# Reordering the stage 4 software pipeline (quantized feed-forward) across the Scalar, Vector and Tensor engine streams

A Trainium2 kernel in raw Bass, reviewed for correctness before it was run.

## The reference

~~~python
import numpy as np
import jax
import jax.numpy as jnp
def _softmax(x, axis=-1):
    return jax.nn.softmax(x, axis=axis)
def _gelu(x):
    return jax.nn.gelu(x, approximate=True)
def _silu(x):
    return jax.nn.silu(x)
def _sigmoid(x):
    return jax.nn.sigmoid(x)
def _layernorm(x, axis=-1, eps=1e-05):
    m = jnp.mean(x, axis=axis, keepdims=True)
    v = jnp.var(x, axis=axis, keepdims=True)
    return (x - m) / jnp.sqrt(v + eps)
def _scatter_add(tgt, idx, src, axis=0):
    return tgt.at[idx].add(src)
def _segment_sum(src, seg, n):
    return jax.ops.segment_sum(src, seg, n)
kernel_name = 'mk_xattn_ffn_d2_seqx_r4_e23bf9'
def setup_inputs(seed: int=0):
    np.random.seed(seed)
    _w = jnp.asarray
    def _rec_inputs():
        import jax
        import jax.numpy as jnp
        _rk = jax.random.key(seed)
        x = 7.22e-05 + 1 * jax.random.normal(jax.random.fold_in(_rk, 1), (32, 112, 256), jnp.float32)
        _lenS = 112 - jax.random.randint(jax.random.fold_in(_rk, 7), (32,), 0, max(1, 112 // 4) + 1, jnp.int32)
        _lenS2 = 375 - jax.random.randint(jax.random.fold_in(_rk, 8), (32,), 0, max(1, 375 // 4) + 1, jnp.int32)
        _ctx_1024P = jax.random.normal(jax.random.fold_in(_rk, 11), (32, 16, 256), jnp.float32)
        _ctx_1024c = jax.random.dirichlet(jax.random.fold_in(_rk, 511), 0.3 * jnp.ones((16,), jnp.float32), (32, 375))
        _ctx_1024t = jnp.einsum('bsk,bkd->bsd', _ctx_1024c, _ctx_1024P)
        _ctx_1024t = _ctx_1024t * jax.lax.rsqrt(jnp.mean(jnp.square(_ctx_1024t)) + 1e-12) * 0.953939
        ctx_1024 = 4.13588e-05 + 0.999923 * (_ctx_1024t + 0.3 * jax.random.normal(jax.random.fold_in(_rk, 611), (32, 375, 256), jnp.float32))
        return (x, ctx_1024)
    x, ctx_1024 = _rec_inputs()
    def _L0_xattn_setup():
        import jax, jax.numpy as jnp
        import numpy as np
        B, SQ, SK, D = (4, 512, 512, 256)
        key = jax.random.key(seed)
        ks = jax.random.split(key, 8)
        s = 1.0 / np.sqrt(D)
        return {'input_seq': jax.random.normal(ks[0], (B, SQ, D), jnp.float32), 'condition_seq': jax.random.normal(ks[1], (B, SK, D), jnp.float32), 'Wq': jax.random.normal(ks[2], (D, D), jnp.float32) * s, 'bq': jnp.zeros((D,), jnp.float32), 'Wk': jax.random.normal(ks[3], (D, D), jnp.float32) * s, 'bk': jnp.zeros((D,), jnp.float32), 'Wv': jax.random.normal(ks[4], (D, D), jnp.float32) * s, 'bv': jnp.zeros((D,), jnp.float32)}
    _L0_xattn_all = _L0_xattn_setup()
    _L0_xattn_in = {k: v for k, v in _L0_xattn_all.items() if k in ('Wq', 'bq', 'Wk', 'bk', 'Wv', 'bv')}
    del _L0_xattn_all
    def _L0_ffn_setup():
        import jax, jax.numpy as jnp
        import numpy as np
        GROUP = 16
        EPS = 1e-05
        def _dequant(q, scale):
            w = q.astype(jnp.float32) / 7.5 - 1.0
            return w * jnp.repeat(scale, GROUP, axis=1)
        def _qlora_linear(x, q, scale, bias, la, lb):
            w = _dequant(q, scale)
            base = jnp.einsum('btd,od->bto', x, w) + bias
            lora = jnp.einsum('btr,or->bto', jnp.einsum('btd,rd->btr', x, la), lb)
            return base + lora
        def _layernorm(x, g, b):
            mu = jnp.mean(x, axis=-1, keepdims=True)
            var = jnp.mean(jnp.square(x - mu), axis=-1, keepdims=True)
            return (x - mu) * jax.lax.rsqrt(var + EPS) * g + b
        key = jax.random.key(seed)
        ks = jax.random.split(key, 6)
        D, R, B, T = (256, 32, 8, 1024)
        x = jax.random.normal(ks[0], (B, T, D), dtype=jnp.float32)
        qweights = jax.random.randint(ks[1], (6, D, D), 0, 16, dtype=jnp.int32)
        scales = jax.random.uniform(ks[2], (6, D, D // GROUP), dtype=jnp.float32)
        biases = jax.random.normal(ks[3], (6, D), dtype=jnp.float32) * 0.02
        lora_a = jax.random.normal(ks[4], (6, R, D), dtype=jnp.float32) * 0.02
        lora_b = jax.random.normal(ks[5], (6, D, R), dtype=jnp.float32) * 0.02
        ln_gamma = jnp.ones((3, D), dtype=jnp.float32)
        ln_beta = jnp.zeros((3, D), dtype=jnp.float32)
        return {'x': x, 'qweights': qweights, 'scales': scales, 'biases': biases, 'lora_a': lora_a, 'lora_b': lora_b, 'ln_gamma': ln_gamma, 'ln_beta': ln_beta}
    _L0_ffn_all = _L0_ffn_setup()
    _L0_ffn_in = {k: v for k, v in _L0_ffn_all.items() if k in ('qweights', 'scales', 'biases', 'lora_a', 'lora_b', 'ln_gamma', 'ln_beta')}
    del _L0_ffn_all
    def _L1_xattn_setup():
        import jax, jax.numpy as jnp
        import numpy as np
        DIM = 256
        NUM_HEADS = 16
        HEAD_DIM = DIM // NUM_HEADS
        SCALE = HEAD_DIM ** (-0.5)
        key = jax.random.key(seed)
        k1, k2, k3, k4, k5, k6 = jax.random.split(key, 6)
        B, S, L = (4, 2048, 128)
        x = jax.random.normal(k1, (B, S, DIM), dtype=jnp.float32)
        latents = jax.random.normal(k2, (B, L, DIM), dtype=jnp.float32)
        w_q = jax.random.normal(k3, (DIM, DIM), dtype=jnp.float32) * DIM ** (-0.5)
        w_kv = jax.random.normal(k4, (2 * DIM, DIM), dtype=jnp.float32) * DIM ** (-0.5)
        w_out = jax.random.normal(k5, (DIM, DIM), dtype=jnp.float32) * DIM ** (-0.5)
        b_out = jax.random.normal(k6, (DIM,), dtype=jnp.float32) * 0.01
        return {'x': x, 'latents': latents, 'w_q': w_q, 'w_kv': w_kv, 'w_out': w_out, 'b_out': b_out}
    _L1_xattn_all = _L1_xattn_setup()
    _L1_xattn_in = {k: v for k, v in _L1_xattn_all.items() if k in ('w_q', 'w_kv', 'w_out', 'b_out')}
    del _L1_xattn_all
    def _L1_ffn_setup():
        import jax, jax.numpy as jnp
        import numpy as np
        EPS_NORM = 1e-08
        EPS_Q = 1e-05
        def rmsnorm(x, w):
            v = jnp.mean(jnp.square(x.astype(jnp.float32)), axis=-1, keepdims=True)
            x_hat = x * jax.lax.rsqrt(v + EPS_NORM)
            return (x_hat * w).astype(x.dtype)
        def activation_quant(x):
            scale = 127.0 / jnp.clip(jnp.max(jnp.abs(x), axis=-1, keepdims=True), EPS_Q, None)
            return jnp.clip(jnp.round(x * scale), -128, 127) / scale
        def weight_quant(w):
            scale = 1.0 / jnp.clip(jnp.mean(jnp.abs(w)), EPS_Q, None)
            return jnp.clip(jnp.round(w * scale), -1, 1) / scale
        def bitlinear(x, norm_w, w):
            x_norm = rmsnorm(x, norm_w)
            x_q = x_norm + jax.lax.stop_gradient(activation_quant(x_norm) - x_norm)
            w_q = w + jax.lax.stop_gradient(weight_quant(w) - w)
            return jnp.einsum('bsd,hd->bsh', x_q, w_q)
        key = jax.random.key(seed)
        k1, k2, k3 = jax.random.split(key, 3)
        dim, hidden = (256, 1024)
        return {'x': jax.random.normal(k1, (4, 512, dim), dtype=jnp.float32), 'norm1_w': jnp.ones((dim,), jnp.float32), 'w1': jax.random.normal(k2, (hidden, dim), jnp.float32) * 0.02, 'act_scale': jnp.ones((1,), jnp.float32), 'act_bias': jnp.zeros((1,), jnp.float32), 'norm2_w': jnp.ones((hidden,), jnp.float32), 'w2': jax.random.normal(k3, (dim, hidden), jnp.float32) * 0.02}
    _L1_ffn_all = _L1_ffn_setup()
    _L1_ffn_in = {k: v for k, v in _L1_ffn_all.items() if k in ('norm1_w', 'w1', 'act_scale', 'act_bias', 'norm2_w', 'w2')}
    del _L1_ffn_all
    return {'x': x, 'ctx_1024': ctx_1024, 'L0_xattn_Wq': _L0_xattn_in['Wq'], 'L0_xattn_bq': _L0_xattn_in['bq'], 'L0_xattn_Wk': _L0_xattn_in['Wk'], 'L0_xattn_bk': _L0_xattn_in['bk'], 'L0_xattn_Wv': _L0_xattn_in['Wv'], 'L0_xattn_bv': _L0_xattn_in['bv'], 'L0_ffn_qweights': _L0_ffn_in['qweights'], 'L0_ffn_scales': _L0_ffn_in['scales'], 'L0_ffn_biases': _L0_ffn_in['biases'], 'L0_ffn_lora_a': _L0_ffn_in['lora_a'], 'L0_ffn_lora_b': _L0_ffn_in['lora_b'], 'L0_ffn_ln_gamma': _L0_ffn_in['ln_gamma'], 'L0_ffn_ln_beta': _L0_ffn_in['ln_beta'], 'L1_xattn_w_q': _L1_xattn_in['w_q'], 'L1_xattn_w_kv': _L1_xattn_in['w_kv'], 'L1_xattn_w_out': _L1_xattn_in['w_out'], 'L1_xattn_b_out': _L1_xattn_in['b_out'], 'L1_ffn_norm1_w': _L1_ffn_in['norm1_w'], 'L1_ffn_w1': _L1_ffn_in['w1'], 'L1_ffn_act_scale': _L1_ffn_in['act_scale'], 'L1_ffn_act_bias': _L1_ffn_in['act_bias'], 'L1_ffn_norm2_w': _L1_ffn_in['norm2_w'], 'L1_ffn_w2': _L1_ffn_in['w2']}
def reference(x, ctx_1024, L0_xattn_Wq, L0_xattn_bq, L0_xattn_Wk, L0_xattn_bk, L0_xattn_Wv, L0_xattn_bv, L0_ffn_qweights, L0_ffn_scales, L0_ffn_biases, L0_ffn_lora_a, L0_ffn_lora_b, L0_ffn_ln_gamma, L0_ffn_ln_beta, L1_xattn_w_q, L1_xattn_w_kv, L1_xattn_w_out, L1_xattn_b_out, L1_ffn_norm1_w, L1_ffn_w1, L1_ffn_act_scale, L1_ffn_act_bias, L1_ffn_norm2_w, L1_ffn_w2):
    import jax
    import jax.numpy as jnp
    def _L0_xattn_ref(input_seq, condition_seq, Wq, bq, Wk, bk, Wv, bv):
        import jax, jax.numpy as jnp
        import numpy as np
        B, SQ, SK, D = (4, 512, 512, 256)
        q = jnp.einsum('bsd,ed->bse', input_seq, Wq) + bq
        k = jnp.einsum('btd,ed->bte', condition_seq, Wk) + bk
        v = jnp.einsum('btd,ed->bte', condition_seq, Wv) + bv
        scores = jnp.einsum('bse,bte->bst', q, k)
        attn = jax.nn.softmax(scores, axis=-1)
        attended = jnp.einsum('bst,bte->bse', attn, v)
        return attended
    def _L0_ffn_ref(x, qweights, scales, biases, lora_a, lora_b, ln_gamma, ln_beta):
        import jax, jax.numpy as jnp
        import numpy as np
        GROUP = 16
        EPS = 1e-05
        def _dequant(q, scale):
            w = q.astype(jnp.float32) / 7.5 - 1.0
            return w * jnp.repeat(scale, GROUP, axis=1)
        def _qlora_linear(x, q, scale, bias, la, lb):
            w = _dequant(q, scale)
            base = jnp.einsum('btd,od->bto', x, w) + bias
            lora = jnp.einsum('btr,or->bto', jnp.einsum('btd,rd->btr', x, la), lb)
            return base + lora
        def _layernorm(x, g, b):
            mu = jnp.mean(x, axis=-1, keepdims=True)
            var = jnp.mean(jnp.square(x - mu), axis=-1, keepdims=True)
            return (x - mu) * jax.lax.rsqrt(var + EPS) * g + b
        h = x
        for blk in range(3):
            i0, i1 = (2 * blk, 2 * blk + 1)
            y = _qlora_linear(h, qweights[i0], scales[i0], biases[i0], lora_a[i0], lora_b[i0])
            y = _layernorm(y, ln_gamma[blk], ln_beta[blk])
            y = jax.nn.gelu(y, approximate=False)
            y = _qlora_linear(y, qweights[i1], scales[i1], biases[i1], lora_a[i1], lora_b[i1])
            h = y + h
        return h
    def _L1_xattn_ref(x, latents, w_q, w_kv, w_out, b_out):
        import jax, jax.numpy as jnp
        import numpy as np
        DIM = 256
        NUM_HEADS = 16
        HEAD_DIM = DIM // NUM_HEADS
        SCALE = HEAD_DIM ** (-0.5)
        B, L, _ = latents.shape
        S = x.shape[1]
        q = latents @ w_q.T
        kv = x @ w_kv.T
        k, v = jnp.split(kv, 2, axis=-1)
        q = q.reshape(B, L, NUM_HEADS, HEAD_DIM)
        k = k.reshape(B, S, NUM_HEADS, HEAD_DIM)
        v = v.reshape(B, S, NUM_HEADS, HEAD_DIM)
        attn = jnp.einsum('blhd,bshd->bhls', q, k) * SCALE
        attn = jax.nn.softmax(attn, axis=-1)
        out = jnp.einsum('bhls,bshd->blhd', attn, v)
        out = out.reshape(B, L, DIM)
        return out @ w_out.T + b_out
    def _L1_ffn_ref(x, norm1_w, w1, act_scale, act_bias, norm2_w, w2):
        import jax, jax.numpy as jnp
        import numpy as np
        EPS_NORM = 1e-08
        EPS_Q = 1e-05
        def rmsnorm(x, w):
            v = jnp.mean(jnp.square(x.astype(jnp.float32)), axis=-1, keepdims=True)
            x_hat = x * jax.lax.rsqrt(v + EPS_NORM)
            return (x_hat * w).astype(x.dtype)
        def activation_quant(x):
            scale = 127.0 / jnp.clip(jnp.max(jnp.abs(x), axis=-1, keepdims=True), EPS_Q, None)
            return jnp.clip(jnp.round(x * scale), -128, 127) / scale
        def weight_quant(w):
            scale = 1.0 / jnp.clip(jnp.mean(jnp.abs(w)), EPS_Q, None)
            return jnp.clip(jnp.round(w * scale), -1, 1) / scale
        def bitlinear(x, norm_w, w):
            x_norm = rmsnorm(x, norm_w)
            x_q = x_norm + jax.lax.stop_gradient(activation_quant(x_norm) - x_norm)
            w_q = w + jax.lax.stop_gradient(weight_quant(w) - w)
            return jnp.einsum('bsd,hd->bsh', x_q, w_q)
        h = bitlinear(x, norm1_w, w1)
        h = act_scale * jnp.square(jax.nn.relu(h)) + act_bias
        y = bitlinear(h, norm2_w, w2)
        return y
    x = x + _L0_xattn_ref(_layernorm(x, axis=-1), ctx_1024, L0_xattn_Wq, L0_xattn_bq, L0_xattn_Wk, L0_xattn_bk, L0_xattn_Wv, L0_xattn_bv)
    x = x + _L0_ffn_ref(_layernorm(x, axis=-1), L0_ffn_qweights, L0_ffn_scales, L0_ffn_biases, L0_ffn_lora_a, L0_ffn_lora_b, L0_ffn_ln_gamma, L0_ffn_ln_beta)
    x = x + _L1_xattn_ref(ctx_1024, _layernorm(x, axis=-1), L1_xattn_w_q, L1_xattn_w_kv, L1_xattn_w_out, L1_xattn_b_out)
    x = x + _L1_ffn_ref(_layernorm(x, axis=-1), L1_ffn_norm1_w, L1_ffn_w1, L1_ffn_act_scale, L1_ffn_act_bias, L1_ffn_norm2_w, L1_ffn_w2)
    return x
_drawn_inputs = setup_inputs
def setup_inputs(seed=0):
    import zlib
    import numpy as np
    out = dict(_drawn_inputs(seed))
    spreads = {'L0_xattn_bq': (0.0, 0.1),
     'L0_xattn_bk': (0.0, 2.0),
     'L0_xattn_bv': (0.0, 0.1),
     'L0_ffn_ln_gamma': (1.0, 0.2),
     'L0_ffn_ln_beta': (0.0, 0.1),
     'L1_ffn_norm1_w': (1.0, 0.6),
     'L1_ffn_norm2_w': (1.0, 0.6)}
    factors = {'L0_ffn_biases': 8.0,
     'L0_ffn_lora_a': 4.945,
     'L0_ffn_lora_b': 4.821,
     'L1_xattn_b_out': 38.916}
    for name, (base, spread) in spreads.items():
        noise = np.random.default_rng([zlib.crc32(name.encode()), seed]).standard_normal(out[name].shape)
        drawn = base * np.exp(spread * noise) if base else spread * noise
        out[name] = jnp.asarray(drawn.astype(out[name].dtype))
    for name, factor in factors.items():
        out[name] = (out[name] * factor).astype(out[name].dtype)
    return out
~~~

## The kernel before

This version passed the check below.

Parts that the change does not touch are left out, as marked.

~~~python
from contextlib import ExitStack
import concourse.bass as bass
from concourse import mybir
F32 = mybir.dt.float32
BF16 = mybir.dt.bfloat16
I32 = mybir.dt.int32
ALU = mybir.AluOpType
ACT = mybir.ActivationFunctionType
AX_X = mybir.AxisListType.X
P = 128
ROUND = 12582912.0
def xattn_ffn_kernel(
    nc, x, ctx_1024, L0_xattn_Wq, L0_xattn_bq, L0_xattn_Wk, L0_xattn_bk, L0_xattn_Wv, L0_xattn_bv,
    L0_ffn_qweights, L0_ffn_scales, L0_ffn_biases, L0_ffn_lora_a, L0_ffn_lora_b, L0_ffn_ln_gamma,
    L0_ffn_ln_beta, L1_xattn_w_q, L1_xattn_w_kv, L1_xattn_w_out, L1_xattn_b_out, L1_ffn_norm1_w,
    L1_ffn_w1, L1_ffn_act_scale, L1_ffn_act_bias, L1_ffn_norm2_w, L1_ffn_w2, out,
):
    B, L, D = x.shape
    T = ctx_1024.shape[1]
    KC = D // P
    TC = 3
    TP = T // TC
    H, DH = 16, D // 16
    H8 = P // DH
    AHEAD = 7
    HQ = H // 4
    VW = DH + 1
    NLIN = L0_ffn_qweights.shape[0]
    NBLK = NLIN // 2
    GROUPS = L0_ffn_scales.shape[2]
    R = L0_ffn_lora_a.shape[1]
    GB = 4
    NG = B // GB
    GN = GB * L
    HID = L1_ffn_w1.shape[0]
    HC = HID // P
    SLOTS = 6
    KS = SLOTS * DH
    LN_EPS, RMS_EPS, Q_EPS = 1e-5, 1e-8, 1e-5
    assert TP * TC == T and KS + 3 <= P and NG % 2 == 0 and B % 2 == 0
    kd = nc.dram_tensor("k_parts_dram", [B, 3, DH, H, T], BF16, kind="Internal").ap()
    qd = nc.dram_tensor("q_parts_dram", [3, B, KC, DH, H8, L], BF16, kind="Internal").ap()
    with ExitStack() as ctx:
        def alloc(stack, name, shape, dt=F32):
            return stack.enter_context(nc.sbuf_tensor(name, shape, dt))
        def sb(name, shape, dt=F32):
            return alloc(ctx, name, shape, dt)
        def sem(name):
            return ctx.enter_context(nc.semaphore(name))
# ... lines 50 to 129 left out
        VPAD = 16
# ... lines 131 to 201 left out
        bank = ctx.enter_context(nc.psum_tensor("bank", [P, 8, 512], F32))
# ... lines 203 to 212 left out
        LIN = [banks(4 * s, 2)[0:L, :].rearrange("p (t d) -> p t d", t=GB) for s in range(2)]
        YT = [bank[:, 4 * s + 2:4 * s + 4, 0:GN] for s in range(2)]
# ... lines 215 to 235 left out
        ENG = ("pe", "act", "dve", "pool", "sp")
# ... lines 237 to 409 left out
        def _(pool):
# ... lines 411 to 460 left out
            def root(i, k, s):
# ... lines 462 to 466 left out
                pool.tensor_tensor(rs2[s][:, :], ve2[s][:, :], mhalf[0:L, 0:GB], ALU.pow).then_inc(f_rs[s], 1)
            def roots(i, more):
                root(i, 0, 1)
                root(i, 1, 1)
                for k in range(2, NBLK + 2):
                    root(i, k, 0)
                    root(i, k, 1)
                if more:
                    root(i + 1, 0, 0)
                    root(i + 1, 1, 0)
# ... lines 477 to 540 left out
        def _(act):
# ... lines 542 to 577 left out
                if not isinstance(b, int) or b >= 1:
                    att_out(b - 1, 1 - par)
                act.wait_ge(a_bias, b + 1)
                act.activation(pr[:, :], S1, ACT.Exp, bias=ebias[:, :], accum_out=psum_row[:, :]).then_inc(a_P, 1)
                act.wait_ge(a_K, b + 1)
                if not isinstance(b, int) or b >= 2:
                    act.wait_ge(k_stored[par], 96 * n)
                act.activation(kp[par][:, 0], KT1, ACT.Copy).then_inc(a_k1, 1)
                act.wait_ge(a_V, b + 1)
                act.activation(v_view[0:TP, row(b), :].rearrange("p o n -> p (o n)"), V1, ACT.Copy).then_inc(a_Vs, 1)
            over_batches(act, step1)
            att_out(B - 1, 1)
            stage_end(act, "act", 2)
            def plain(i, k, s, dst):
                act.wait_ge(f_T[s], 5 * i + k + 1)
                act.activation(dst[s][:, :, :], YT[s], ACT.Copy).then_inc(f_yT[s], 1)
            def gelu(i, k, s):
                act.wait_ge(f_T[s], 5 * i + k + 2)
                for c in range(KC):
                    last = act.activation(yT[s][:, c, :], YT[s][:, c, :], ACT.Gelu,
                                          bias=bcol[:, k, c:c + 1], scale=gcol[:, k, c:c + 1])
                last.then_inc(f_yT[s], 1)
            def q_first(i, s):
                act.wait_ge(q_free, i + 1)
                act.wait_ge(f_q[s], i + 1)
                act.activation(qp[s][:, 0], YT[s], ACT.Copy, scale=DH ** -0.5).then_inc(f_qa[s], 1)
            def q_second(i, s):
                act.wait_ge(f_qb[s], 2 * i + 1)
                act.activation(qp[s][:, 1], qr[:, :, :], ACT.Copy).then_inc(f_qa[s], 1)
            def turn2(i, more):
                plain(i, 0, 1, hT)
                for k in range(NBLK):
                    gelu(i, k, 0)
                    gelu(i, k, 1)
                plain(i, NBLK + 1, 0, yT)
                q_first(i, 0)
                q_second(i, 0)
                plain(i, NBLK + 1, 1, yT)
                if more:
                    plain(i + 1, 0, 0, hT)
                q_first(i, 1)
                q_second(i, 1)
            plain(0, 0, 0, hT)
            with act.Fori(0, NG // 2 - 1) as i:
                turn2(i, True)
            turn2(NG // 2 - 1, False)
            stage_end(act, "act", 3)
            def exps(b, u):
                act.wait_ge(c_B, 12 * b + u + 1)
                if not isinstance(b, int) or 12 * b + u >= 4:
                    act.wait_ge(c_PV, 12 * b + u - 3)
                act.activation(pT[:, u % 4, :], B3[u % 3][0:TP], ACT.Exp).then_inc(c_P, 1)
            def pv_out(b):
                act.wait_ge(c_PV, 12 * b + 12)
                act.activation(pvs[:, :, :], PV3, ACT.Copy).then_inc(c_pvs, 1)
            def o_out(b):
                act.wait_ge(c_FB, b + 1)
                act.activation(oT[:, :, :], OT3, ACT.Copy).then_inc(c_oT, 1)
            def m_out(b):
                act.wait_ge(c_mT, b + 1)
                act.activation(mrow[:, :], M3, ACT.Copy).then_inc(c_mrow, 1)
            def step3(b, par, n):
                if not isinstance(b, int) or b >= 1:
                    pv_out(b - 1)
                for u in range(12):
                    exps(b, u)
                    if u == 3 and (not isinstance(b, int) or b >= 1):
                        o_out(b - 1)
                    if u == 10 and (not isinstance(b, int) or b < B - 1):
                        m_out(b + 1)
            m_out(0)
            over_thirds(act, step3)
            pv_out(B - 1)
            o_out(B - 1)
            stage_end(act, "act", 4)
            def relu(b, par):
                act.wait_ge(g_M1, b + 1)
                act.activation(th[par][:, :], H4[par], ACT.Relu, scale=am4[par][:, 2:3]).then_inc(g_th, 1)
                act.wait_ge(g_th, b + 1)
                act.activation(uh[par][:, :], th[par][:, :], ACT.Square).then_inc(g_uh, 1)
            def squares(b, par):
                act.wait_ge(g_hh, b + 1)
                act.activation(sq4[:, :], th[par][:, :], ACT.Square, accum_out=am4[par][:, 3:4]).then_inc(g_ss, 1)
            def shift_up(b, par):
                act.wait_ge(g_k2, b + 1)
                act.activation(uh[par][:, :], gh[par][:, :], ACT.Identity, scale=am4[par][:, 6:7],
                               bias=roundc[0:L, :]).then_inc(g_d2, 1)
            def xq_out(b, par):
                act.wait_ge(g_T1, b + 1)
                act.activation(xqT[:, :, :], XT4, ACT.Copy, bias=-ROUND).then_inc(g_xqT, 1)
            def hq_out(b, par):
                act.wait_ge(g_T2, b + 1)
                act.activation(hqT[:, :, :].rearrange("p (a c) l -> p a (c l)", a=2), HT4, ACT.Copy, bias=-ROUND).then_inc(g_hqT, 1)
            def step4(b, par, n):
                later = not isinstance(b, int) or b >= 1
                relu(b, par)
                if later:
                    shift_up(b - 1, 1 - par)
                squares(b, par)
                if later:
                    hq_out(b - 1, 1 - par)
                if not isinstance(b, int) or b < B - 1:
                    xq_out(b + 1, 1 - par)
            xq_out(0, 0)
            over_batches(act, step4, tail=2)
            shift_up(B - 1, 1)
            hq_out(B - 1, 1)
        @block.vector
        def _(dve):
            chain = [0]
            def link(ins):
                chain[0] += 1
                ins.then_inc(dstep, 1)
                dve.wait_ge(dstep, chain[0])
            dve.wait_ge(ld_attn, 80)
            for k in range(KC):
                last = dve.tensor_copy(bk_bc[:, k, :], bkc[:, k:k + 1].broadcast_to([P, P]))
            last.then_inc(bk_ready, 1)
            dve.wait_ge(ld_x, 64)
            for b in range(B):
                dve.bn_stats(bst[:, b, :], xs[:, b, :]).then_inc(dstep, 1)
            chain[0] += B
            for b in range(B):
                dve.wait_ge(dstep, b + 1)
                dve.bn_aggr(mvx[:, b, :], bst[:, b, :]).then_inc(mvx_ready, 1)
            dve.wait_ge(ld_ffq, 16 * NLIN)
            dve.wait_ge(ld_ffs, 16 * (2 * NLIN + 2 + 3 * NBLK))
            for i in range(NLIN):
                link(dve.tensor_scalar(deq[:, i], rqi[:, i], 1.0 / 7.5, -1.0, ALU.mult, ALU.add))
                for k in range(KC):
                    last = dve.tensor_tensor(
                        deq[:, i, k].rearrange("p (g n) -> p g n", g=GROUPS),
                        deq[:, i, k].rearrange("p (g n) -> p g n", g=GROUPS),
                        rsc[:, i, k].unsqueeze(2).broadcast_to([P, GROUPS, D // GROUPS]), ALU.mult)
                last.then_inc(deq_ready, 1)
            link(dve.tensor_copy(b1p[0:1, 0], rb1[0:1]))
            link(dve.tensor_tensor(rb1r[0:1], rb1[0:1], b1p[0:1, 0], ALU.subtract))
            link(dve.tensor_copy(b1p[0:1, 1], rb1r[0:1]))
            link(dve.tensor_tensor(b1p[0:1, 2], rb1r[0:1], b1p[0:1, 1], ALU.subtract))
            dve.memset(b1parts[:, :, :], 0.0).then_inc(b1p_ready, 3)
            dve.wait_ge(wabs_sum, 1)
            link(dve.tensor_scalar(wmean[:, :], bank[:, 2, 0:2], 1.0 / (HID * D), Q_EPS, ALU.mult, ALU.max))
            link(dve.reciprocal(wscale, wmean[:, :]))
            for j, w in enumerate((rw1, rw2)):
                w = w.rearrange("p k d -> p (k d)")
                link(dve.tensor_scalar(w, w, wscale[:, j:j + 1], ROUND, ALU.mult, ALU.add))
                dve.tensor_scalar(w, w, ROUND + 1.0, ROUND - 1.0, ALU.min, ALU.max).then_inc(wtern_ready, 1)
            stage_end(dve, "dve", 1)
            def x2(b, par):
                dve.wait_ge(a_O, b + 1)
                dve.wait_ge(a_xbv, b + 1)
                dve.wait_ge(a_rinv, b + 1)
                dve.scalar_tensor_tensor(xs[:, row(b), :].rearrange("p o d -> p (o d)"), O1, rinv[:, :],
                                         xbv[par][:, :], ALU.mult, ALU.add).then_inc(a_x2, 1)
            def step1(b, par, n):
                dve.wait_ge(a_T, b + 1)
                dve.tensor_copy(xnT[:, :, :], XT1).then_inc(a_xnT, 1)
                dve.tensor_copy(ctxT[:, 0, :], KT1[:, 0, :]).then_inc(a_ctxT0, 1)
                dve.wait_ge(a_xn, b + 1)
                dve.tensor_tensor_reduce(out=junk1[:, :], in0=xn[par][:, :], in1=wr_bc[0:L, :], scale=1.0, scalar=0.0,
                                         op0=ALU.mult, op1=ALU.add, accum_out=rraw[:, :]).then_inc(a_r0, 1)
                dve.wait_ge(a_Q, b + 1)
                for k in range(KC):
                    last = dve.tensor_scalar(qT[:, k, :], QT1[:, k, :], cq[:, k:k + 1], None, ALU.add)
                last.then_inc(a_Qs, 1)
                dve.wait_ge(a_r0, b + 1)
                dve.tensor_scalar(rrow[:, :], rraw[:, :], bqbk[0:L, :], None, ALU.add).then_inc(a_r, 1)
                if not isinstance(b, int) or b >= 1:
                    x2(b - 1, 1 - par)
                dve.wait_ge(a_S, b + 1)
                dve.tensor_reduce(negmx[:, :], S1, AX_X, ALU.max, negate=True).then_inc(a_mx, 1)
                dve.wait_ge(a_mx, b + 1)
                dve.wait_ge(a_r, b + 1)
                dve.tensor_tensor(nshift[:, :], negmx[:, :], rrow[:, :], ALU.subtract).then_inc(a_sh, 1)
                dve.wait_ge(a_sh, b + 1)
                dve.tensor_tensor(ebias[:, :], nshift[:, :], rrow[:, :], ALU.add).then_inc(a_bias, 1)
                dve.wait_ge(a_P, b + 1)
                dve.reciprocal(rinv[:, :], psum_row[:, :]).then_inc(a_rinv, 1)
                dve.wait_ge(a_k1, b + 1)
                if not isinstance(b, int) or b >= 1:
                    dve.wait_ge(a_k3, b)
                dve.tensor_tensor(kr[:, :, :], KT1, kp[par][:, 0], ALU.subtract).then_inc(a_kr, 1)
                dve.wait_ge(a_PT, b + 1)
                dve.tensor_copy(prT[:, :, :], PT1).then_inc(a_PTs, 1)
            over_batches(dve, step1)
            x2(B - 1, 1)
            stage_end(dve, "dve", 2)
            def stats(e, s, tile, wait=None):
                for t in range(GB):
                    if wait:
                        wait(t)
                    dve.bn_stats(bs2[s][:, t, :], tile(t)).then_inc(f_bs[s], 1)
                for t in range(GB):
                    dve.wait_ge(f_bs[s], 4 * e + t + 1)
                    apart(dve, passed_dve)
                    last = dve.bn_aggr(mv2[s][:, t, :], bs2[s][:, t, :])
# ... lines 774 to 813 left out
            def q_third(i, s):
                dve.wait_ge(f_qa[s], 2 * i + 2)
                dve.tensor_tensor(qp[s][:, 2], qr[:, :, :], qp[s][:, 1], ALU.subtract).then_inc(f_qb[s], 1)
            def turn2(i, more):
                norm_rows(i, 0, 1)
                norm_lin(i, 0, 1)
# ... lines 820 to 830 left out
                q_third(i, 0)
                if more:
                    norm_rows(i + 1, 0, 0)
                q_left(i, 1)
                q_third(i, 1)
                if more:
                    norm_lin(i + 1, 0, 0)
            norm_rows(0, 0, 0)
# ... lines 839 to 887 left out
                dve.wait_ge(c_stats, 2 * b + 1)
                apart(dve, passed_dve)
                dve.bn_aggr(mv3[:, :], bs3[:, :]).then_inc(c_stats, 1)
            def keep4(b):
                dve.wait_ge(c_stats, 2 * b + 2)
                dve.tensor_copy(mv4[:, row(b), :].rearrange("p o d -> p (o d)"), mv3[:, :])
            def step3(b, par, n):
                later = not isinstance(b, int) or b >= 1
                last = (par + 2) % 3
                for k in range(H):
                    if k < H - AHEAD:
                        if not isinstance(b, int) or b < B - 1:
                            maxima(b + 1, k + AHEAD)
                    elif not isinstance(b, int) or b < B - 2:
                        maxima(b + 2, k - (H - AHEAD))
                    if later and k == 1:
                        norm_o(b - 1)
                    if later and k == 5:
                        x4(b - 1)
                    if later and k == 10:
                        stats4(b - 1)
                    if later and k == 11:
                        aggregate4(b - 1)
                    if later and k == 12:
                        keep4(b - 1)
                    if k == H - AHEAD - 1 and (not isinstance(b, int) or b < B - 1):
                        parts_m(b + 1)
            for h in range(H):
                maxima(0, h)
            parts_m(0)
            for h in range(AHEAD):
                maxima(1, h)
            over_thirds(dve, step3)
            norm_o(B - 1)
            x4(B - 1)
            stats4(B - 1)
            aggregate4(B - 1)
            keep4(B - 1)
            stage_end(dve, "dve", 4)
            dve.wait_ge(g_pre, 1)
            dve.wait_ge(ld_norm, 32)
            dve.memset(roundc[:, :], ROUND)
            def clip(dst, src, sig):
                dve.tensor_scalar(dst, src, ROUND + 127.0, ROUND - 128.0, ALU.min, ALU.max).then_inc(sig, 1)
            def activate(b, par):
                dve.wait_ge(g_uh, b + 1)
                dve.tensor_scalar(th[par][:, :], uh[par][:, :], asc[0:L, :], abi[0:L, :],
                                  ALU.mult, ALU.add).then_inc(g_hh, 1)
            def max_x(b, par):
                dve.wait_ge(g_y, b + 1)
                dve.tensor_reduce(am4[par][:, 0:1], y4[par][:, :], AX_X, ALU.max, apply_absolute_value=True).then_inc(g_am, 1)
            def factor_x(b, par):
                dve.wait_ge(g_am, b + 1)
                dve.tensor_scalar(am4[par][:, 8:9], am4[par][:, 0:1], Q_EPS, 1.0 / 127.0, ALU.max, ALU.mult).then_inc(g_cstep, 1)
            def factors_x(b, par):
                dve.wait_ge(g_cstep, 2 * b + 1)
                dve.reciprocal(am4[par][:, 1:2], am4[par][:, 8:9]).then_inc(g_cstep, 1)
                dve.tensor_scalar(am4[par][:, 2:3], am4[par][:, 0:1], Q_EPS, fw[0:L, 0:1], ALU.max, ALU.mult)
            def round_x(b, par):
                dve.wait_ge(g_cstep, 2 * b + 2)
                dve.tensor_scalar(yw4[:, :], y4[par][:, :], am4[par][:, 1:2], ROUND, ALU.mult, ALU.add).then_inc(g_sh, 1)
            def clip_x(b, par):
                dve.wait_ge(g_sh, b + 1)
                clip(xq4[:, :], yw4[:, :], g_xq)
            def weigh_h(b, par):
                dve.wait_ge(g_hh, b + 1)
                dve.tensor_tensor(gh[par][:, :], th[par][:, :], n2_bc[0:L, :], ALU.mult).then_inc(g_gh, 1)
            def max_h(b, par):
                dve.wait_ge(g_gh, b + 1)
                dve.tensor_reduce(am4[par][:, 9:10], gh[par][:, :], AX_X, ALU.max, apply_absolute_value=True).then_inc(g_am2, 1)
            def factors_h(b, par):
                a = am4[par]
                dve.wait_ge(g_am2, b + 1)
                dve.wait_ge(g_r, b + 1)
                dve.tensor_scalar(a[:, 10:11], a[:, 9:10], a[:, 5:6], Q_EPS, ALU.mult, ALU.max).then_inc(g_mstep, 1)
                dve.wait_ge(g_mstep, 3 * b + 1)
                dve.tensor_scalar(a[:, 11:12], a[:, 10:11], 1.0 / 127.0, None, ALU.mult).then_inc(g_mstep, 1)
                dve.tensor_scalar(a[:, 7:8], a[:, 10:11], fw[0:L, 1:2], None, ALU.mult)
                dve.wait_ge(g_mstep, 3 * b + 2)
                dve.reciprocal(a[:, 12:13], a[:, 11:12]).then_inc(g_mstep, 1)
                dve.wait_ge(g_mstep, 3 * b + 3)
                dve.tensor_scalar(a[:, 6:7], a[:, 12:13], a[:, 5:6], None, ALU.mult).then_inc(g_k2, 1)
            def clip_h(b, par):
                dve.wait_ge(g_d2, b + 1)
                clip(hq4[:, :], uh[par][:, :], g_gq)
            def result(b, par):
                dve.wait_ge(g_M2, b + 1)
                dve.scalar_tensor_tensor(ot4[par][:, :], Y4, am4[par][:, 7:8], xs[:, row(b), :].rearrange("p o d -> p (o d)"),
                                         ALU.mult, ALU.add).then_inc(g_out, 1)
            def step4(b, par, n):
                m = 1 - par
                later = not isinstance(b, int) or b >= 1
                more = not isinstance(b, int) or b < B - 1
                if more:
                    max_x(b + 1, m)
                activate(b, par)
                if more:
                    factor_x(b + 1, m)
                weigh_h(b, par)
                if more:
                    factors_x(b + 1, m)
                if later:
                    clip_h(b - 1, m)
                if more:
                    round_x(b + 1, m)
                max_h(b, par)
                if more:
                    clip_x(b + 1, m)
                if later:
                    if not isinstance(b, int) or b >= 3:
                        dve.wait_ge(out_stored[m], 16 * (n if par else n - 1))
                    result(b - 1, m)
                factors_h(b, par)
            max_x(0, 0)
            factor_x(0, 0)
            factors_x(0, 0)
            round_x(0, 0)
            clip_x(0, 0)
            step4(0, 0, 0)
            step4(1, 1, 0)
            step4(2, 0, 1)
            step4(3, 1, 1)
            with dve.Fori(0, (B - 6) // 2) as i:
                step4(2 * i + 4, 0, i + 2)
                step4(2 * i + 5, 1, i + 2)
            step4(B - 2, 0, B // 2 - 1)
            step4(B - 1, 1, B // 2 - 1)
            clip_h(B - 1, 1)
            dve.wait_ge(out_stored[1], 16 * (B // 2 - 1))
            result(B - 1, 1)
        @block.tensor
        def _(pe):
            mm = pe.matmul
            job = [0]
            def jb():
                if job[0] >= 8:
                    pe.wait_ge(w_evac, job[0] - 7)
                return bank[:, job[0] % 8, :]
            def done(ins):
                ins.then_inc(w_job, 1)
                job[0] += 1
            def over_rows(o, lhs, rhs):
                for k in range(KC):
                    last = mm(o, lhs(k), rhs(k), start=(k == 0), stop=(k == KC - 1))
                return last
            pe.wait_ge(id_made, 1)
            pe.wait_ge(ld_attn, 80)
            o = jb()
            for m in range(KC):
                last = over_rows(o[:, m * D:(m + 1) * D], lambda k: rWq[:, k, m * P:(m + 1) * P], lambda k: rWk[:, k, :])
            done(last)
            o = jb()
            pe.wait_ge(bk_ready, 1)
            done(over_rows(o[:, 0:D], lambda k: bk_bc[:, k, :], lambda k: rWq[:, k, :]))
            o = jb()
            for m in range(KC):
                last = over_rows(o[:, m:m + 1], lambda k: rWk[:, k, m * P:(m + 1) * P], lambda k: bqc[:, k:k + 1])
            done(last)
            o = jb()
            done(over_rows(o[:, 0:1], lambda k: bk_bc[:, k, :], lambda k: bqc[:, k:k + 1]))
            def transposed(w):
                o = jb()
                for k in range(KC):
                    for m in range(KC):
                        last = pe.transpose(o[:, k * D + m * P:k * D + (m + 1) * P], w[:, m, k * P:(k + 1) * P], ident[:, :])
                done(last)
            transposed(rWv)
            pe.wait_ge(ld_w1x, 96)
            transposed(rwkv1[:, 0:KC])
            transposed(rwkv1[:, KC:2 * KC])
            transposed(rwq1)
            transposed(rwo1)
            pe.wait_ge(ld_ffs, 16 * (2 * NLIN + 2 + 3 * NBLK))
            for i in range(0, NLIN, 2):
                o = jb()
                for j in range(2):
                    for m in range(KC):
                        last = pe.transpose(o[0:R, j * D + m * P:j * D + (m + 1) * P], rlb[:, i + j, m, :], ident[:, :])
                done(last)
            lora_jobs = job[0]
            for i in range(NLIN):
                o = jb()
                pe.wait_ge(deq_ready, i + 1)
                pe.wait_ge(w_evac, lora_jobs)
                for k in range(KC):
                    for m in range(KC):
                        dst = o[:, k * D + m * P:k * D + (m + 1) * P]
                        mm(dst, deq[:, i, m, k * P:(k + 1) * P], ident[:, :], start=True, stop=False)
                        last = mm(dst, rla[0:R, i, k * P:(k + 1) * P], lbT[0:R, i, m * P:(m + 1) * P],
                                  start=False, stop=True)
                done(last)
            o = jb()
            assert job[0] % 8 == 2
            pe.wait_ge(wabs_ready, 2)
            mm(o[:, 0:2], onesf, wabs, start=True, stop=True).then_inc(wabs_sum, 1)
            pe.wait_ge(wtern_ready, 1)
            for k in range(KC):
                for half in range(2):
                    o = jb()
                    for m in range(4):
                        last = pe.transpose(o[:, m * P:(m + 1) * P], rw1[:, half * 4 + m, k * P:(k + 1) * P], ident[:, :])
                    done(last)
            pe.wait_ge(wtern_ready, 2)
            for c in range(0, HC, 2):
                o = jb()
                for j in range(2):
                    for m in range(KC):
                        last = pe.transpose(o[:, j * D + m * P:j * D + (m + 1) * P], rw2[:, m, (c + j) * P:(c + j + 1) * P], ident[:, :])
# ... lines 1096 to 1120 left out
            def step1(b, par, n):
                turn_in(b, par, n)
                later = not isinstance(b, int) or b >= 1
                if later:
                    attend(b - 1, 1 - par)
                pe.wait_ge(a_xnT, b + 1)
                for m in range(KC):
                    last = over_rows(QT1[:, m, :], lambda k: Aqk[:, k, m * P:(m + 1) * P], lambda k: xnT[:, k, :])
                last.then_inc(a_Q, 1)
                if later:
                    project(b - 1)
                pe.wait_ge(a_ctxT0, b + 1)
# ... lines 1133 to 1137 left out
                last.then_inc(a_K, 1)
                if later:
                    pe.wait_ge(a_Vs, b)
                for c in range(TC):
# ... lines 1142 to 1179 left out
            def query(i, s):
# ... lines 1181 to 1183 left out
                last.then_inc(f_q[s], 1)
            def turn2(i, more):
                turn(i, 0, 1)
                turn(i, 1, 0)
# ... lines 1188 to 1201 left out
                turn(i, NBLK + 1, 1)
                if more:
                    turn(i + 1, 0, 0)
                query(i, 1)
                if more:
                    first_linear(i + 1, 0, 0)
            turn(0, 0, 0)
# ... lines 1209 to 1233 left out
                    h = 4 * g + j
                    last = mm(B3[c][:, j * L:(j + 1) * L], ks[par][:, h * T + c * TP:h * T + c * TP + P],
                              qs[par][:, h * L:(h + 1) * L], start=True, stop=True)
                last.then_inc(c_B, 1)
            def weigh(b, par, g, c):
                u = 3 * g + c
                if u == 0:
                    pe.wait_ge(c_vaug, b + 1)
                    if not isinstance(b, int) or b >= 1:
                        pe.wait_ge(c_pvs, b)
                pe.wait_ge(c_P, 12 * b + u + 1)
                for j in range(4):
                    h = 4 * g + j
                    last = mm(PV3[32 * j:32 * j + 32, g, :], vaug[par][:, c, h * VW:h * VW + 32],
                              pT[:, u % 4, j * L:(j + 1) * L], start=(c == 0), stop=(c == TC - 1),
                              tile_position=(0, 32 * j))
                last.then_inc(c_PV, 1)
            def fin_rows(b):
                pe.wait_ge(c_pvs, b + 1)
                if not isinstance(b, int) or b >= 1:
                    pe.wait_ge(c_x4, b)
                pe.wait_ge(c_mrow, b + 2 if not isinstance(b, int) else min(b + 2, B))
                for g in range(HQ):
                    last = pe.transpose(F3[:, g, :], pvs[:, g, :], ident[:, :])
                last.then_inc(c_FA, 1)
            def fin_turn(b):
                pe.wait_ge(c_on, b + 1)
                for k in range(KC):
                    last = pe.transpose(OT3[:, k, :], on[:, k * P:(k + 1) * P], ident[0:L, 0:L])
                last.then_inc(c_FB, 1)
            def fin_project(b):
                pe.wait_ge(c_oT, b + 1)
                over_rows(O3, lambda k: oT[:, k, :], lambda k: woT[:, k, :]).then_inc(c_FC, 1)
            def step3(b, par, n):
                later = not isinstance(b, int) or b >= 1
                heads = [(b + 1, (par + 1) % 3, n + (par == 2), h) for h in range(AHEAD, H)]
                if isinstance(b, int) and b == B - 1:
                    heads = []
                if not isinstance(b, int) or b < B - 2:
                    heads += [(b + 2, (par + 2) % 3, n + (par >= 1), h) for h in range(AHEAD)]
                for g in range(HQ + 1):
                    for c in range(TC):
                        if g < HQ:
                            scores(b, par, g, c)
                        if heads:
                            scores_for_max(*heads.pop(0))
                        if g > 0:
                            weigh(b, par, g - 1, c)
                        if later and (g, c) == (0, 1):
                            fin_rows(b - 1)
                        if later and (g, c) == (1, 0):
                            fin_turn(b - 1)
                        if later and (g, c) == (1, 2):
                            fin_project(b - 1)
                        if (g, c) == (3, 1) and (not isinstance(b, int) or b < B - 1):
                            turn_m(b + 1)
                if heads:
                    scores_for_max(*heads.pop(0))
            pe.wait_ge(c_ones, 1)
            for h in range(H):
                scores_for_max(0, 0, 0, h)
            turn_m(0)
            for h in range(AHEAD):
                scores_for_max(1, 1, 0, h)
            over_thirds(pe, step3)
            fin_rows(B - 1)
            fin_turn(B - 1)
            fin_project(B - 1)
            stage_end(pe, "pe", 4)
            def in_turn(b):
                pe.wait_ge(g_xq, b + 1)
                for k in range(KC):
                    last = pe.transpose(XT4[:, k, :], xq4[:, k * P:(k + 1) * P], ident[0:L, 0:L])
                last.then_inc(g_T1, 1)
            def in_product(b, par):
                pe.wait_ge(g_xqT, b + 1)
                for half in range(2):
                    last = over_rows(H4[par][:, half * 512:(half + 1) * 512], lambda k: xqT[:, k, :],
                                     lambda k: w1T[:, k, half * 512:(half + 1) * 512])
                last.then_inc(g_M1, 1)
            def out_turn(b):
                pe.wait_ge(g_gq, b + 1)
                for c in range(HC):
                    last = pe.transpose(HT4[:, c // 4, (c % 4) * L:(c % 4 + 1) * L], hq4[:, c * P:(c + 1) * P], ident[0:L, 0:L])
                last.then_inc(g_T2, 1)
            def out_product(b):
                pe.wait_ge(g_hqT, b + 1)
                if not isinstance(b, int) or b >= 1:
                    pe.wait_ge(g_out, b)
                for c in range(HC):
                    last = mm(Y4, hqT[:, c, :], w2T[:, c, :], start=(c == 0), stop=(c == HC - 1))
                last.then_inc(g_M2, 1)
            def step4(b, par, n):
                later = not isinstance(b, int) or b >= 1
                more = not isinstance(b, int) or b < B - 1
                if later:
                    out_turn(b - 1)
                    out_product(b - 1)
                if more:
                    in_turn(b + 1)
                    in_product(b + 1, 1 - par)
            in_turn(0)
            in_product(0, 0)
            over_batches(pe, step4, tail=2)
            out_turn(B - 1)
            out_product(B - 1)
_INS = ['x', 'ctx_1024', 'L0_xattn_Wq', 'L0_xattn_bq', 'L0_xattn_Wk', 'L0_xattn_bk', 'L0_xattn_Wv', 'L0_xattn_bv',
        'L0_ffn_qweights', 'L0_ffn_scales', 'L0_ffn_biases', 'L0_ffn_lora_a', 'L0_ffn_lora_b', 'L0_ffn_ln_gamma',
        'L0_ffn_ln_beta', 'L1_xattn_w_q', 'L1_xattn_w_kv', 'L1_xattn_w_out', 'L1_xattn_b_out', 'L1_ffn_norm1_w',
        'L1_ffn_w1', 'L1_ffn_act_scale', 'L1_ffn_act_bias', 'L1_ffn_norm2_w', 'L1_ffn_w2']
def kernel(**inputs):
    import numpy as _np
    import concourse.bacc as _bacc
    from concourse import mybir as _mybir
    from concourse.bass_utils import run_bass_kernel_spmd as _run
    nc = _bacc.Bacc("TRN2", target_bir_lowering=False, num_devices=1)
    arrays, args = {}, []
    for name in _INS:
        a = _np.ascontiguousarray(inputs[name])
        arrays[f"in_{name}_dram"] = a
        args.append(nc.dram_tensor(f"in_{name}_dram", a.shape, _mybir.dt.from_np(a.dtype), kind="ExternalInput").ap())
    shape = tuple(inputs["x"].shape)
    out = nc.dram_tensor("out_0_dram", shape, _mybir.dt.float32, kind="ExternalOutput").ap()
    xattn_ffn_kernel(nc, *args, out)
    r = _run(nc, [arrays], core_ids=[0])
    return r.results[0]["out_0_dram"]
~~~

## The change

The change reschedules the last stage so that each engine's per-batch step starts with the work that unblocks the others. ScalarE finishes the previous batch's rounding shift before the current relu. VectorE completes the whole input quantization of the next batch before activating the current one, and delays the previous batch's result until after `factors_h`. TensorE runs the current batch's first product at the head of its own step instead of at the tail of the previous one. The arithmetic is unchanged; the aim is fewer stalls between engines.

~~~diff
--- before.py
+++ after.py
@@ -669,14 +669,14 @@
                 act.wait_ge(g_T2, b + 1)
                 act.activation(hqT[:, :, :].rearrange("p (a c) l -> p a (c l)", a=2), HT4, ACT.Copy, bias=-ROUND).then_inc(g_hqT, 1)
             def step4(b, par, n):
                 later = not isinstance(b, int) or b >= 1
+                if later:
+                    shift_up(b - 1, 1 - par)
                 relu(b, par)
                 if later:
-                    shift_up(b - 1, 1 - par)
+                    hq_out(b - 1, 1 - par)
                 squares(b, par)
-                if later:
-                    hq_out(b - 1, 1 - par)
                 if not isinstance(b, int) or b < B - 1:
                     xq_out(b + 1, 1 - par)
             xq_out(0, 0)
             over_batches(act, step4, tail=2)
@@ -979,26 +979,23 @@
                 later = not isinstance(b, int) or b >= 1
                 more = not isinstance(b, int) or b < B - 1
                 if more:
                     max_x(b + 1, m)
-                activate(b, par)
-                if more:
                     factor_x(b + 1, m)
-                weigh_h(b, par)
-                if more:
-                    factors_x(b + 1, m)
                 if later:
                     clip_h(b - 1, m)
                 if more:
+                    factors_x(b + 1, m)
                     round_x(b + 1, m)
+                    clip_x(b + 1, m)
+                activate(b, par)
+                weigh_h(b, par)
                 max_h(b, par)
-                if more:
-                    clip_x(b + 1, m)
+                factors_h(b, par)
                 if later:
                     if not isinstance(b, int) or b >= 3:
                         dve.wait_ge(out_stored[m], 16 * (n if par else n - 1))
                     result(b - 1, m)
-                factors_h(b, par)
             max_x(0, 0)
             factor_x(0, 0)
             factors_x(0, 0)
             round_x(0, 0)
@@ -1325,16 +1322,15 @@
                 last.then_inc(g_M2, 1)
             def step4(b, par, n):
                 later = not isinstance(b, int) or b >= 1
                 more = not isinstance(b, int) or b < B - 1
+                in_product(b, par)
                 if later:
                     out_turn(b - 1)
                     out_product(b - 1)
                 if more:
                     in_turn(b + 1)
-                    in_product(b + 1, 1 - par)
             in_turn(0)
-            in_product(0, 0)
             over_batches(pe, step4, tail=2)
             out_turn(B - 1)
             out_product(B - 1)
 _INS = ['x', 'ctx_1024', 'L0_xattn_Wq', 'L0_xattn_bq', 'L0_xattn_Wk', 'L0_xattn_bk', 'L0_xattn_Wv', 'L0_xattn_bv',
~~~

## The check

The check is the build for the chip, then a run in the instruction-level simulator with its race detector on. The run must end, and the outputs must be finite and agree with the reference within bounds. The ways it can end:

A. it passes
B. a data race: two accesses to the same memory (SBUF, PSUM or DRAM) that nothing orders, a PSUM bank conflict among them
C. a semaphore race: a wait that different increments can meet, or an increment or clear that is not ordered with a wait and can change what the wait sees
D. deadlock or hang: instructions wait on each other for ever, whether the build finds the cycle, the simulator stops, or the run times out
E. NaN or inf turns up in an output or on the way
F. wrong values: finite, but they differ from the reference by more than the check allows
G. a read of memory that was never written or still holds another tile's data, or an access out of bounds
H. the build refuses the kernel: no space, an operand or instruction that the hardware rules do not allow, or a check of the builder such as low-precision accumulation
I. the chip stops the program with an error

## The review, before the run

Only order changes, so the question is which orderings the old sequence gave for free. Below, b is the step.

**Deadlock.** In step b, `in_product(b)` needs `g_xqT` b+1 from `xq_out(b)`, which ran in step b-1. `shift_up(b-1)` needs `g_k2` b from the previous Vector step. `clip_h(b-1)` needs that shift, `out_turn(b-1)` needs the clip, and `hq_out(b-1)` needs the turn. `relu(b)` precedes `hq_out`, so `activate(b)` and `squares(b)` proceed. `in_turn(b+1)` needs `g_xq` b+2, which is now produced earlier. `out_product(b-1)` needs `g_out` b-1 from the end of Vector step b-1. No cycle appears.

**Counts.** `g_cstep` rises twice per batch and `g_mstep` three times. The waits `2*b+1`, `2*b+2` and `3*b+1` to `3*b+3` still match. Each semaphore keeps one producing engine. The `out_stored` thresholds are untouched.

**Buffers found safe**
- `H4[par]`: `in_product(b)` follows `xq_out(b)`, which follows `relu(b-2)` on ScalarE.
- `XT4`: `in_turn(b+1)` follows `in_product(b)`, which waited for `xq_out(b)`.
- `xqT`: `xq_out(b+1)` waits for `in_turn(b+1)`, issued after `in_product(b)` on the same engine.
- `HT4`, `hqT`, `Y4`: the `g_hqT`, `g_T2` and `g_out` waits still close each reuse.
- `hq4`: `clip_h(b-1)` follows `shift_up(b-1)`, which follows `hq_out(b-2)` and its `g_T2` wait.
- `uh[par]`: `relu(b)` depends through `g_xq` on `clip_x(b)`, which sits after `clip_h(b-2)` in Vector step b-1.
- `th`, `gh`, and `am4` columns 2, 3, 5, 6 and 7: each reuse is two batches apart, behind `g_uh`, `g_r` or `g_d2`.
- `yw4`: written and read only by VectorE, with completed instructions between.

**`xq4`, the doubtful buffer.** It has a single copy. `clip_x(b+1)` writes it and TensorE's `in_turn(b)` reads it. No wait in `clip_x` names the reader; it waits only on `g_sh`, VectorE's own semaphore.

In the old order, `activate(b)` ran before `clip_x(b+1)`. Its wait `dve.wait_ge(g_uh, b + 1)` led back through `relu(b)`, `g_M1`, `in_product(b)`, `g_xqT` and `xq_out(b)` to `g_T1` b+1, so `in_turn(b)` had finished.

Now `clip_x(b+1)` precedes `activate(b)`. For b ≥ 1 another path exists. `clip_h(b-1)` waits for `g_d2` ≥ b, and `shift_up(b-1)` comes after `xq_out(b)` in ScalarE's order, which waited for `g_T1` b+1.

For b = 0 that path is absent, because `clip_h` is under `if later`. VectorE runs `clip_x(0)`, then `max_x(1)` (`g_y` ≥ 2), `factor_x(1)` (`g_am` ≥ 2), `factors_x(1)` (`g_cstep` ≥ 3), `round_x(1)` (`g_cstep` ≥ 4) and `clip_x(1)` (`g_sh` ≥ 2). All but `g_y` are VectorE's own.

`g_y` apparently comes from the omitted Pool code. Batch 1's `y4` uses the other buffer, so it has no evident reason to wait for a TensorE transpose. It also cannot follow the Pool's batch 0 root: the old Vector step already waited for `g_y` 2 before `activate(0)`, and that would have deadlocked.

So in step 0 the write `clip(xq4[:, :], yw4[:, :], g_xq)` for batch 1 has no ordering against the transposes of batch 0. In time the transposes probably win, since five Vector instructions intervene, so the values would likely be right. A detector that works from ordering should still report the pair.

**Numerics, shapes, memory.** Operands, dtypes and tiles are unchanged.

Least trust: `clip_x(b + 1, m)` in the Vector `step4(0, 0, 0)`, before any wait that reaches TensorE.

A 0.17, B 0.74, C 0.02, D 0.03, E 0.01, F 0.02, G 0.005, H 0.004, I 0.001

Forecast: B

## The result

The version failed with a data race.

~~~text
RaceCondition: Single-core race (core 0)
WRITE(xq4) without proper synchronization with prior op READ(xq4) which is PE instruction #5918, but this WRITE is only synchronized with PE instructions through #5917.
Prior Instruction I-6334 :  PE Matmult wait:S[g_xq]>=1 out=[dt.float32@bank_set:[[4096, 128], [1, 112]]] in=[dt.float32@ident_set:[[128, 112], [1, 112]], dt.float32@xq4_set:[[256, 112], [1, 128]]] start_tensor_calc=True stop_tensor_calc=True is_transpose=True tile_size=(128, 128) tile_position=(0, 0) 
Current Instruction I-3585 : DVE TensorScalarPtr wait:S[g_sh]>=2 out=[dt.float32@xq4_set:[[256, 112], [1, 256]]] in=[dt.float32@yw4_set:[[256, 112], [1, 256]], 12583039, 12582784] op0=AluOpType.min reverse0=False op1=AluOpType.max reverse1=False apply_transpose=False is_tensor_scalar_addr=False is_scalar_tensor_tensor=False is_tensor_tensor_scan=False negate_second_output=False  update:S[g_xq]++1
~~~

## The repair

A later version passed the same check. Against the failing version:

~~~diff
--- before.py
+++ after.py
@@ -942,18 +942,20 @@
             def factors_x(b, par):
                 dve.wait_ge(g_cstep, 2 * b + 1)
                 dve.reciprocal(am4[par][:, 1:2], am4[par][:, 8:9]).then_inc(g_cstep, 1)
                 dve.tensor_scalar(am4[par][:, 2:3], am4[par][:, 0:1], Q_EPS, fw[0:L, 0:1], ALU.max, ALU.mult)
             def round_x(b, par):
                 dve.wait_ge(g_cstep, 2 * b + 2)
                 dve.tensor_scalar(yw4[:, :], y4[par][:, :], am4[par][:, 1:2], ROUND, ALU.mult, ALU.add).then_inc(g_sh, 1)
             def clip_x(b, par):
                 dve.wait_ge(g_sh, b + 1)
+                if not isinstance(b, int) or b >= 1:
+                    dve.wait_ge(g_T1, b)
                 clip(xq4[:, :], yw4[:, :], g_xq)
             def weigh_h(b, par):
                 dve.wait_ge(g_hh, b + 1)
                 dve.tensor_tensor(gh[par][:, :], th[par][:, :], n2_bc[0:L, :], ALU.mult).then_inc(g_gh, 1)
             def max_h(b, par):
                 dve.wait_ge(g_gh, b + 1)
                 dve.tensor_reduce(am4[par][:, 9:10], gh[par][:, :], AX_X, ALU.max, apply_absolute_value=True).then_inc(g_am2, 1)
             def factors_h(b, par):
                 a = am4[par]
~~~

## Why

The fault lies in the Vector hunk of the change. It moves `clip_x(b + 1, m)` ahead of `activate(b, par)` in `step4`.

The two instructions can be identified by their waits. The current instruction is a DVE min/max from `yw4` into `xq4` with `wait:S[g_sh]>=2`. `clip_x` waits with `dve.wait_ge(g_sh, b + 1)`, so this is b = 1, which `step4(0, 0, 0)` calls. The prior instruction is a PE transpose reading `xq4` with `wait:S[g_xq]>=1`. `in_turn` waits with `pe.wait_ge(g_xq, b + 1)`, so this is b = 0, the call `in_turn(0)` before the loop. Since it carries the wait, it is presumably the first of that call's two transposes.

There is one `xq4`, with no `[par]` index. Before it overwrites batch 0's quantized rows with batch 1's, VectorE must know that TensorE has read them.

In the failing order VectorE runs these steps after `clip_x(0, 0)`:

- `max_x(1)` waits `g_y` ≥ 2.
- `factor_x(1)` waits `g_am` ≥ 2.
- `factors_x(1)` waits `g_cstep` ≥ 3.
- `round_x(1)` waits `g_cstep` ≥ 4.
- `clip_x(1)` waits `g_sh` ≥ 2.

`clip_h` is skipped, because `later` is false at b = 0. All these semaphores except `g_y` are incremented by VectorE itself. The incrementer of `g_y` is in code left out, but the tool settles it: the write "is only synchronized with PE instructions through #5917", and the read is #5918. No path through `g_y` reaches the transpose. That everything earlier is ordered fits a barrier in `stage_end(pe, "pe", 4)`, whose body is left out.

The earlier version had the order by accident of position. There `activate(0)` preceded `clip_x(1)`. Its wait on `g_uh` ≥ 1 needed `relu(0)`, which needed `g_M1` from `in_product(0)`. That needed `g_xqT` from `xq_out(0)`, which had waited for `g_T1` ≥ 1, the increment on the last transpose of `in_turn(0)`.

Later trips keep a path. In step b ≥ 1, `clip_h(b - 1)` precedes `clip_x(b + 1)` and waits `g_d2` ≥ b. The matching `shift_up(b - 1)` follows `xq_out(b)` on ScalarE, which waited for `g_T1` ≥ b + 1. By the code, only the write for batch 1 is exposed.

The repair adds `dve.wait_ge(g_T1, b)` to `clip_x` for b ≥ 1. For `clip_x(1)` this is `g_T1` ≥ 1. The increment sits on the last transpose, and the Trainium skill's TensorE page says matmuls start and complete in program order, so both reads are finished. This cures the fault: the writer now waits for the reader. The guard on `b >= 1` leaves the first write, which has no earlier reader in this stage, without a wait. In the later trips the wait restates an order the code already has.

The wait adds no cycle. `in_turn(b)` needs `g_xq` ≥ b + 1 from `clip_x(b)`, which comes earlier in VectorE's order, and the repaired version ran to its end and passed. The repair keeps the whole reordering, so the moved `in_product`, `shift_up`, `hq_out`, `result` and `factors_h` needed no repair.

The evidence does not settle whether a wait for batch 1 alone would have passed (not run), because the added wait stands in every later trip as well. Nor does it show whether the failing version would have produced wrong numbers.

## On a chip

By the code it can do harm: if VectorE's write for batch 1 landed before TensorE read batch 0, batch 0 would be computed from batch 1's quantized rows, silently wrong. The Trainium skill's architecture overview says that engines run in parallel, synchronized only by semaphores, and calls unsynchronized access to the same memory a real hazard. Five Vector instructions lie between the two clips, so the transposes would probably win, but nothing shown measures that.

## The review in hindsight

The review named the cause, the instruction pair and the trip, and its letter was right. The deciding step was to ask of the single-copy `xq4` not whether the batches look far apart but which wait of the writer leads to the reader: "No wait in `clip_x` names the reader; it waits only on `g_sh`, VectorE's own semaphore."

It then found the old path through `activate(b)` and tested its replacement per trip. The path through `clip_h(b-1)` holds for b ≥ 1 and vanishes at b = 0 under `if later`. Checking only the steady state would have passed the kernel.

The one open link was `g_y`, whose producer is left out. The review narrowed it by inference, noting that the old Vector step already waited for `g_y` 2 before `activate(0)`, so `g_y` could not depend on work behind `activate(0)`. That does not exclude a path from the transposes of `in_turn(0)`, for which the review said only that there was no evident reason. The tool's "through #5917" excludes it. No real flaw stands out.

## What to carry to other kernels

When instructions within one engine's stream are reordered, list for each reused buffer, the single-copy ones first, the wait that leads from the new write back to the last read on another engine. That order may have come only from an unrelated instruction which used to stand in front. Check the first trip separately: a path through work done only under a condition such as `if later` does not exist there. A direct wait by the writer on the reader's completion semaphore, with the count of the last read, moves with the instruction and does not lean on its neighbours. After each move, check again that the count is right and that the wait can still be met.
